# A change to a kernel

A Trainium2 kernel in raw Bass. Each change is traced through the code before it is run; then its result is given, and at the end why.

## The inputs

From the reference program:

~~~python
kernel_name = 'mk_perceiver_d1_seqx_r4_1ae3d5'
~~~

The reference program's inputs, by name, type and shape:

~~~text
x: float32 [2, 64, 256]
ctx_1024: float32 [2, 1024, 256]
L0_xattn_Wq: float32 [256, 1024]
L0_xattn_Wkv: float32 [256, 2048]
L0_xattn_null_key: float32 [64]
L0_xattn_null_value: float32 [64]
L0_xattn_Wout: float32 [1024, 256]
L0_xattn_bout: float32 [256]
L0_attn_Wq: float32 [256, 256]
L0_attn_Wk: float32 [256, 256]
L0_attn_Wv: float32 [256, 512]
L0_attn_Wg: float32 [256, 512]
L0_attn_Wgk1: float32 [256, 16]
L0_attn_Wgk2: float32 [16, 256]
L0_attn_bgk2: float32 [256]
L0_attn_Wo: float32 [512, 256]
L0_attn_g_norm_weight: float32 [128]
L0_ffn_wg: float32 [256, 8]
L0_ffn_fc1_w: float32 [8, 1024, 256]
L0_ffn_fc1_b: float32 [8, 1024]
L0_ffn_fc2_w: float32 [8, 1024, 256]
L0_ffn_fc2_b: float32 [8, 256]
L0_ffn_ln_gamma: float32 [256]
L0_ffn_ln_beta: float32 [256]
~~~

## The kernel

This version passes the check below. Parts that the changes do not touch are left out, as marked.

~~~python
from contextlib import ExitStack
import numpy as np
import concourse.bass as bass
from concourse import mybir
F32 = mybir.dt.float32
F32R = mybir.dt.float32r
U32 = mybir.dt.uint32
ALU = mybir.AluOpType
ACT = mybir.ActivationFunctionType
AX = mybir.AxisListType
P = 128
B, S, D = 2, 64, 256
NK = 1024
# ... lines 14 to 26 stand in the diff
GATE_NORM = 16.0
E, FH = 8, 1024
FC = FH // P
N_TOK = B * S
CAP = 2 * int(1.25 * ((N_TOK + E - 1) // E))
SLOTS = 64
# ... lines 33 to 39 stand in the diff
    t = np.arange(P)
    c[:, C_EYE:C_EYE + P] = np.eye(P)
# ... lines 42 to 49 stand in the diff
        cols = t[right]
        same = block[:, None] == block[None, cols]
        c[:, C_MASK + n * 64:C_MASK + (n + 1) * 64] = same & ~right[:, None]
        u, at = t[:, None], t[None, :]
        in_right = (u >= edge[None, :]) & (u <= at)
# ... lines 55 to 58 left out
def block_kernel(nc, a, out):
    with ExitStack() as whole:
        def sem(name):
            return whole.enter_context(nc.semaphore(name))
        def alloc(stack, name, shape, dt=F32):
            return stack.enter_context(nc.sbuf_tensor(name, shape, dt))
        ps = whole.enter_context(nc.psum_tensor("ps", [P, 8, 512], F32))
        def keep(name, shape, dt=F32):
            return alloc(whole, name, shape, dt)
        const = keep("const", [P, C_WIDTH])
        eye = const[:, C_EYE:C_EYE + P]
# ... lines 70 to 77 stand in the diff
        xn = keep("xn", [P, D])
        xnT = keep("xnT", [P, DC, P])
        bout = keep("bout", [P, D])
        gamma = keep("gamma", [P, D])
        beta = keep("beta", [P, D])
        gnorm = keep("gnorm", [P, LDV])
        stat = keep("stat", [P, 4, 16])
# ... lines 85 to 87 left out
        w_lg = keep("w_lg", [P, DC, LH * LDV])
        w_lo = keep("w_lo", [P, LH, D])
        w_gk1 = keep("w_gk1", [P, DC, LR])
        w_gk2 = keep("w_gk2", [32, LH * LDK])
        w_route = keep("w_route", [P, DC, E])
# ... lines 93 to 127 stand in the diff
        for e in range(E):
            w1.append(keep(f"w1_{e}", [P, DC, FH]))
            w2.append(keep(f"w2_{e}", [P, FC, D]))
        lin = ExitStack()
        lqT = alloc(lin, "lqT", [P, 2, 2, P])
        lkT = alloc(lin, "lkT", [P, 2, P])
        lowT = alloc(lin, "lowT", [32, P])
        gate = alloc(lin, "gate", [P, 4, LH * LDK])
        lv = alloc(lin, "lv", [P, LH * LDV])
# ... lines 137 to 143 stand in the diff
        lstat = alloc(lin, "lstat", [P, 4, LH])
        lin.close()
        moe = whole
        rt = alloc(moe, "rt", [P, 16, 8])
# ... lines 148 to 152 left out
        xd = alloc(moe, "xd", [P, DC, E * SLOTS])
        hid = alloc(moe, "hid", [P, FH])
        hu = alloc(moe, "hu", [P, FC, 2, CAP])
        ht = alloc(moe, "ht", [P, FC, 2, CAP])
        hT = alloc(moe, "hT", [P, 2, FC, 2, SLOTS])
# ... lines 158 to 167 stand in the diff
        ld_small = sem("ld_small")
        ld_exp = [sem(f"ld_exp{e}") for e in range(E)]
        st_out = sem("st_out")
        dve_seq = sem("dve_seq")
        act_seq = sem("act_seq")
        var_ready = sem("var_ready")
        rstd_ready = sem("rstd_ready")
        xn_ready = sem("xn_ready")
# ... lines 176 to 181 stand in the diff
        nk_tanh = sem("nk_tanh")
        null_psum = sem("null_psum")
        null_ready = sem("null_ready")
        wk_high = sem("wk_high")
        wk_ready = sem("wk_ready")
        ctxT_high = sem("ctxT_high")
# ... lines 188 to 193 stand in the diff
        el_ready = sem("el_ready")
# ... lines 195 to 205 stand in the diff
        low_ready = sem("low_ready")
        logit_psum = sem("logit_psum")
        qk_psum = sem("qk_psum")
        qk_ready = sem("qk_ready")
# ... lines 210 to 224 left out
        lr_ready = sem("lr_ready")
# ... lines 226 to 250 left out
        out_ready = sem("out_ready")
        units = [(b, c, g) for b in range(B) for c in range(NC) for g in range(G)]
        NU = len(units)
        STEPS = NU * KT
# ... lines 255 to 260 stand in the diff
            def load_chunk(n):
                b, c = n // NC, n % NC
# ... lines 263 to 286 stand in the diff
            sp.dma_start(gnorm[:], rows("gnorm")).then_inc(ld_small, 16)
            sp.dma_start(b1[:], a["b1"]).then_inc(ld_small, 16)
            for e in range(E):
                half = SLOTS * (e % 2)
                sp.dma_start(b2[half:half + SLOTS, e // 2, :],
                             a["b2"][e:e + 1, :].broadcast_to([SLOTS, D])).then_inc(ld_small, 16)
            sp.dma_start(w_v[:], a["Wkv"][:, INNER:2 * INNER].rearrange("(c p) n -> p c n", p=P)).then_inc(ld_wv, 16)
            sp.dma_start(w_out[:], chunked("Wout")).then_inc(ld_wv, 16)
            load_chunk(2)
            sp.dma_start(w_lq[:], chunked("lWq")).then_inc(ld_lin, 16)
            sp.dma_start(w_lk[:], chunked("lWk")).then_inc(ld_lin, 16)
            sp.dma_start(w_lv[:], chunked("lWv")).then_inc(ld_lin, 16)
            sp.dma_start(w_lg[:], chunked("lWg")).then_inc(ld_lin, 16)
            sp.dma_start(w_lo[:], chunked("lWo")).then_inc(ld_lin, 16)
# ... lines 301 to 315 stand in the diff
                    sp.wait_ge(wo_psum, 1)
                sp.dma_start(w1[e][:], a["fc1T"][e].rearrange("(c p) n -> p c n", p=P)).then_inc(ld_exp[e], 16)
                sp.dma_start(w2[e][:], a["fc2"][e].rearrange("(c p) n -> p c n", p=P)).then_inc(ld_exp[e], 16)
            sp.wait_ge(out_ready, 1)
            sp.dma_start(out, fin[:, 2, :]).then_inc(st_out, 16)
# ... lines 321 to 343 stand in the diff
            def link(ins):
                seq[0] += 1
                ins.then_inc(act_seq, 1)
                act.wait_ge(act_seq, seq[0])
# ... lines 348 to 377 stand in the diff
                if s >= NE:
                    act.wait_ge(esum_ready, s - NE + 1)
                    act.wait_ge(mix_done, s - NE + 1)
                nc.scalar.activation(ex[:, r], ps[:, S_BANK + s % 2], ACT.Exp, scale=DH ** -0.5)
                nc.scalar.activation(ex_h[:, r], ps[:, S_BANK + s % 2], ACT.Exp, scale=DH ** -0.5).then_inc(e_ready, 1)
                if s + KT < STEPS:
# ... lines 384 to 391 stand in the diff
            link(nc.scalar.activation(gate[:, 0], ps[:, 3, 0:D], ACT.Abs))
            link(nc.scalar.activation(gate[:, 1], gate[:, 0], ACT.Exp, scale=-1.0))
            nc.scalar.activation(gate[:, 2], gate[:, 1], ACT.Ln, bias=1.0).then_inc(gln_ready, 1)
# ... lines 395 to 397 left out
            for pair in range(2):
                act.wait_ge(dec_psum, pair + 1)
                bank = (6, 2)[pair]
                src = ps[:, bank:bank + 2, :].rearrange("p a n -> p (a n)")[:, 0:NL * P]
                nc.scalar.activation(decay[:, pair].rearrange("p l t -> p (l t)"), src, ACT.Exp,
                                     scale=1.0 / GATE_NORM).then_inc(dec_ready, 1)
            act.wait_ge(g_psum, 1)
            nc.scalar.activation(silu[:, 0], ps[:, 5], ACT.Tanh, scale=0.5).then_inc(gtanh_ready, 1)
# ... lines 406 to 412 left out
            nc.scalar.activation(rt[:, 2], rt[:, 1], ACT.Exp, accum_out=rt[:, 3, 0:1]).then_inc(rexp_ready, 1)
            act.wait_ge(xd_psum, 2)
            copy(xd[:, 1], ps[:, 5], xd_ready)
            for n in range(E // 2):
# ... lines 417 to 421 left out
                for half in range(2):
# ... lines 423 to 425 left out
                    nc.scalar.activation(ht[:, 4 * half:4 * half + 4], hu[:, 4 * half:4 * half + 4], ACT.Tanh,
                                         scale=0.5).then_inc(ht_ready, 1)
# ... lines 428 to 431 left out
        def _(dve):
            V = nc.vector
            seq = [0]
            def link(ins):
                seq[0] += 1
                ins.then_inc(dve_seq, 1)
                dve.wait_ge(dve_seq, seq[0])
            def norm_stats(n, src):
                link(V.bn_stats(stat[:, n, 0:6], src))
                link(V.bn_aggr(stat[:, n, 6:8], stat[:, n, 0:6]))
                V.tensor_scalar(stat[:, n, 8:9], stat[:, n, 7:8], LN_EPS, None, ALU.add).then_inc(var_ready, 1)
            def normalise(n, dst, src):
                dve.wait_ge(rstd_ready, n + 1)
                return V.tensor_scalar(dst, src, stat[:, n, 6:7], stat[:, n, 9:10], ALU.subtract, ALU.mult)
# ... lines 446 to 495 stand in the diff
                r = s % NE
                dve.wait_ge(e_ready, s + 1)
# ... lines 498 to 537 stand in the diff
            for r in range(2):
                rows = slice(64 * r, 64 * r + 64)
                V.tensor_scalar(lqT[rows, :, r, :], qk[rows, 0], LDK ** -0.5, None, ALU.mult).then_inc(qk_ready, 1)
            V.tensor_copy(lkT[:], qk[:, 1]).then_inc(qk_ready, 1)
# ... lines 542 to 545 left out
            for pair in range(2):
                dve.wait_ge(dec_ready, pair + 1)
                V.tensor_tensor(kx[:, pair], decay[:, pair],
                                lkT[:, pair].unsqueeze(1).broadcast_to([P, NL, P]), ALU.mult).then_inc(kx_ready, 1)
                for n, half in enumerate(LEVELS):
# ... lines 551 to 558 stand in the diff
            for n, half in enumerate(LEVELS):
                dve.wait_ge(lev_psum, 2 + n // 2)
                src = ps[:, (1, 6, 7)[n // 2], 256 * (n % 2):256 * (n % 2) + 256].rearrange("p (h m l) -> p h m l", h=LH, l=half)
                mask = const[:, C_MASK + 64 * n:C_MASK + 64 * n + 64].bitcast(U32).rearrange("p (m l) -> p m l", l=half)
                mask = mask.unsqueeze(1).broadcast_to([P, LH, 64 // half, half])
# ... lines 564 to 572 left out
            V.scalar_tensor_tensor(out=lo[:, 1].rearrange("p (h d) -> p h d", d=LDV),
                                   in0=silu[:, 1].rearrange("p (h d) -> p h d", d=LDV), scalar=0.5,
                                   in1=gnorm[:].unsqueeze(1).broadcast_to([P, LH, LDV]), op0=ALU.mult,
                                   op1=ALU.mult).then_inc(v_ready, 1)
            dve.wait_ge(sq_ready, 1)
            link(V.tensor_reduce(lstat[:, 0], lo[:, 0].rearrange("p (h d) -> p h d", d=LDV), AX.X, ALU.add))
            V.tensor_scalar(lstat[:, 1], lstat[:, 0], 1.0 / LDV, LN_EPS, ALU.mult, ALU.add).then_inc(ms_ready, 1)
            dve.wait_ge(lr_ready, 1)
# ... lines 581 to 584 left out
            V.tensor_tensor(lo[:, 0], lo[:, 2], lo[:, 1], ALU.mult).then_inc(lo_ready, 1)
# ... lines 586 to 589 left out
            V.tensor_tensor(x2[:], x2[:], beta[:], ALU.add).then_inc(x2_ready, 1)
# ... lines 591 to 611 left out
            V.scalar_tensor_tensor(out=onehot[:], in0=slot_no, scalar=slot[1], in1=onehot[:], op0=ALU.is_equal,
                                   op1=ALU.add).then_inc(oh_ready, 1)
# ... lines 614 to 619 left out
            link(V.tensor_scalar(rt[:, 13, 0:2], rt[:, 11, 0:2], rt[:, 12, 2:3], None, ALU.mult))
            dve.wait_ge(xd_psum, 1)
            V.tensor_copy(xd[:, 0], ps[:, 3]).then_inc(xd_ready, 1)
            dve.wait_ge(oh_ready, 1)
            link(V.tensor_scalar(gated[:], slot_no, slot[0], rt[:, 13, 0:1], ALU.is_equal, ALU.mult))
# ... lines 625 to 631 stand in the diff
                    dve.wait_ge(hidT_psum, 2 * n + half + 1)
                    if n >= 1:
                        dve.wait_ge(hT_ready, 2 * (n - 1) + half + 1)
                    bias = b1[:, 2 * n:2 * n + 2, chunks].rearrange("p e c -> p c e").unsqueeze(3)
                    V.tensor_tensor(hu[:, chunks],
                                    ps[:, 6 + half].rearrange("p (c e s) -> p c e s", c=4, e=2)[:, :, :, 0:CAP],
                                    bias.broadcast_to([P, 4, 2, CAP]), ALU.add).then_inc(hu_ready, 1)
                for half in range(2):
# ... lines 640 to 643 left out
                    V.scalar_tensor_tensor(out=hT[:, n % 2, chunks, :, 0:CAP], in0=ht[:, chunks], scalar=1.0,
                                           in1=hu[:, chunks], op0=ALU.add, op1=ALU.mult).then_inc(hT_ready, 1)
            def rows_out(n):
# ... lines 647 to 649 left out
                V.scalar_tensor_tensor(out=ysb[:, n % 2], in0=ps[:, 2, 0:D], scalar=0.5, in1=b2[:, n],
                                       op0=ALU.mult, op1=ALU.add).then_inc(y_ready, 1)
# ... lines 652 to 660 left out
            dve.wait_ge(c_psum, E // 2)
# ... lines 662 to 666 left out
            V.tensor_tensor(fin[:, 2], fin[:, 0], x2[:], ALU.add).then_inc(out_ready, 1)
        @block.tensor
        def _(pe):
            MM = nc.tensor.matmul
# ... lines 671 to 675 left out
            def split_product(dst, lhs, rhs, start, stop):
                parts = [(0, 0), (0, 1), (1, 0)]
                for m, (i, j) in enumerate(parts):
# ... lines 679 to 706 stand in the diff
                b, c, g = units[u]
                n = b * NC + c
                pe.wait_ge(el_ready, s + 1)
                pe.wait_ge(ctx_ready, n + 1)
                if b == 1 and c == 0 and t == 0:
                    pe.wait_ge(mixT_ready, DC * (g + 1))
                for half in range(DC):
                    cols = slice(half * P, (half + 1) * P)
                    last = split_product(ps[:, mix_bank(half, g)], [x[:, n % 2, t, cols] for x in (ctx_h, ctx_l)],
# ... lines 716 to 760 stand in the diff
                for c in range(DC):
                    last = MM(ps[:, 1 + j // 4, (j % 4) * P:(j % 4 + 1) * P], w_q[:, c, j * P:(j + 1) * P],
# ... lines 763 to 770 stand in the diff
                last = MM(ps[0:H, 3, 0:P], null_kt[:, j], qT[:, j], start=j == 0, stop=j == NPAIR - 1)
# ... lines 772 to 801 stand in the diff
            for w, weight in enumerate((w_lq, w_lk)):
                for j in range(2):
                    for c in range(DC):
                        last = MM(ps[:, 1, (2 * w + j) * P:(2 * w + j + 1) * P], weight[:, c, j * P:(j + 1) * P],
# ... lines 806 to 808 left out
            MM(ps[:, 3, 0:LH * LDK], lowT[0:LR + 1], w_gk2[0:LR + 1], start=True, stop=True).then_inc(logit_psum, 1)
# ... lines 810 to 816 left out
            for pair in range(2):
                bank = (6, 2)[pair]
                lhs = gate[:, 3, pair * P:(pair + 1) * P]
                MM(ps[:, bank], lhs, const[:, C_DECAY:C_DECAY + 512], start=True, stop=True)
# ... lines 821 to 837 stand in the diff
            pe.wait_ge(v_ready, 1)
            for h in range(LH):
                last = MM(ps[:, 2, h * LDV:(h + 1) * LDV], att[:, h], lv[:, h * LDV:(h + 1) * LDV], start=True,
# ... lines 841 to 856 left out
            MM(ps[:, 2, 0:2 * E], strict, pick[:].rearrange("p k e -> p (k e)"), start=True, stop=False,
               skip_group_check=True)
            MM(ps[:, 2, E:2 * E], ones, pick[:, 0], start=False, stop=True, skip_group_check=True).then_inc(loc_psum, 1)
            pe.wait_ge(oh_ready, 1)
            for c in range(DC):
                MM(ps[:, (3, 5)[c]], xn[:, c * P:(c + 1) * P], onehot[:], start=True, stop=True).then_inc(xd_psum, 1)
# ... lines 863 to 893 left out
            def combine(n):
# ... lines 895 to 897 left out
                MM(ps[:, 4, 0:D], gatedT[:, n], ysb[:, n % 2], start=n == 0, stop=n == E // 2 - 1).then_inc(c_psum, 1)
# ... lines 899 to 924 left out
def kernel(**inputs):
# ... lines 926 to 935 left out
    null_k = np.zeros((P, NPAIR, H), np.float32)
    null_v = np.zeros((H, INNER), np.float32)
    for h in range(H):
        rows = slice(DH * (h % 2), DH * (h % 2) + DH)
# ... lines 940 to 952 left out
~~~

## The check

Each version is built for the chip and then run in the instruction-level simulator with its race detector on. The run must end, and the outputs must be finite and agree with the reference within bounds. A version can fail by a data race, a semaphore race, a deadlock, NaN or inf, wrong values, a read of memory that it has not written, or a refusal by the build. The simulator fills memory that was never written with NaN and refuses most reads of bytes that still belong to an earlier tile. The race detector takes semaphore waits and drains, with what follows from them, as order. Queue order serves between TensorE's matmuls and transposes, except in the row-tile case below; on another engine it does not order a compute instruction's write after an earlier compute instruction's read, whatever the distance. It also counts as data races, when nothing orders them, two engines on one PSUM bank and 32-partition quadrant, reads included; two matmuls from different row tiles of one tiling mode into one bank and quadrant; and two Pool instructions in which different Q7 cores both read or both write the same 16 partitions, the cores being counted from each operand's start partition. A wait on an engine's compute instruction covers its earlier compute instructions. Most reads of SBUF or PSUM bytes last written under another tensor's name are refused, padding included.

## Change 1, to the kernel above

~~~diff
--- before.py
+++ after.py
@@ -14,13 +14,14 @@
 H, DH = 16, 64
 INNER = H * DH
 DC = D // P
-CK = 512
+CK = 256
 NC = NK // CK
 KT = CK // P
 G = 2
 HG = H // G
 PG = HG // 2
 NPAIR = H // 2
+PK = PG // KT
 LH, LDK, LDV, LR = 4, 64, 128, 16
 LEVELS = [32, 16, 8, 4, 2, 1]
 NL = len(LEVELS)
@@ -33,7 +34,7 @@
 LN_EPS = 1e-5
 GATE_EPS = 1.1920929e-07
 assert B * S == P and CAP <= SLOTS
-C_EYE, C_STRICT, C_ONES, C_IOTA8, C_ROWONE, C_MASK, C_DECAY, C_SLOT = 0, 128, 256, 384, 392, 400, 784, 1552
+C_EYE, C_ONES, C_STRICT, C_IOTA8, C_MASK, C_DECAY, C_SLOT = 0, 128, 256, 384, 392, 776, 1544
 C_WIDTH = C_SLOT + E * SLOTS
 def shape_constants():
     c = np.zeros((P, C_WIDTH), np.float32)
@@ -42,8 +43,6 @@
     c[:, C_STRICT:C_STRICT + P] = t[:, None] < t[None, :]
     c[:, C_ONES:C_ONES + P] = 1.0
     c[:, C_IOTA8:C_IOTA8 + E] = np.arange(E)
-    c[:, C_ROWONE] = LN_EPS
-    c[:, C_ROWONE + 1] = -0.5
     for n, half in enumerate(LEVELS):
         block, right = t // (2 * half), t // half % 2 == 1
         edge = block * 2 * half + half
@@ -70,8 +69,8 @@
         strict = const[:, C_STRICT:C_STRICT + P]
         ones = const[:, C_ONES:C_ONES + P]
         iota8 = const[:, C_IOTA8:C_IOTA8 + E]
-        minus_half = const[:, C_ROWONE + 1:C_ROWONE + 2]
         slot_no = const[:, C_SLOT:C_SLOT + E * SLOTS]
+        minus_half = keep("minus_half", [P, LH])
         x0 = keep("x0", [P, D])
         x1 = keep("x1", [P, D])
         x2 = keep("x2", [P, D])
@@ -93,35 +92,38 @@
         b1 = keep("b1", [P, E, FC])
         b2 = keep("b2", [P, E // 2, D])
         attn_a = ExitStack()
+        w_k_stage = alloc(attn_a, "w_k_stage", [P, G, DC, INNER // G])
+        stage_t = alloc(attn_a, "stage_t", [P, 2, DC, CK])
+        stage_n = alloc(attn_a, "stage_n", [P, 2, KT, D])
+        w_k_h = alloc(attn_a, "w_k_h", [P, G, DC, INNER // G], F32R)
+        w_k_l = alloc(attn_a, "w_k_l", [P, G, DC, INNER // G], F32R)
         ctxT_h = alloc(attn_a, "ctxT_h", [P, 2, DC, CK], F32R)
         ctxT_l = alloc(attn_a, "ctxT_l", [P, 2, DC, CK], F32R)
-        w_k_h = alloc(attn_a, "w_k_h", [P, DC, INNER], F32R)
-        w_k_l = alloc(attn_a, "w_k_l", [P, DC, INNER], F32R)
-        stage_t = alloc(attn_a, "stage_t", [P, 2, DC, CK])
-        stage_n = alloc(attn_a, "stage_n", [P, 2, KT, D])
-        keys = alloc(attn_a, "keys", [P, 2 * PG, CK])
+        keys = alloc(attn_a, "keys", [P, 2, PK, CK])
+        keys_h = alloc(attn_a, "keys_h", [P, 2, PG, CK], F32R)
+        keys_l = alloc(attn_a, "keys_l", [P, 2, PG, CK], F32R)
         ctx_h = alloc(attn_a, "ctx_h", [P, 2, KT, D], F32R)
         ctx_l = alloc(attn_a, "ctx_l", [P, 2, KT, D], F32R)
         NE = 4
-        ex = alloc(attn_a, "ex", [P, NE, CK])
-        ex_h = alloc(attn_a, "ex_h", [P, NE, CK], F32R)
-        ex_l = alloc(attn_a, "ex_l", [P, NE, CK], F32R)
-        q_blk = alloc(attn_a, "q_blk", [P, NPAIR, B, P])
+        ex = alloc(attn_a, "ex", [P, NE, 512])
+        ex_h = alloc(attn_a, "ex_h", [P, NE, 512], F32R)
+        ex_l = alloc(attn_a, "ex_l", [P, NE, 512], F32R)
+        q_h = alloc(attn_a, "q_h", [P, NPAIR, B, P], F32R)
+        q_l = alloc(attn_a, "q_l", [P, NPAIR, B, P], F32R)
+        alloc(attn_a, "unused", [P, 1024])
         attn_b = ExitStack()
         w_v = alloc(attn_b, "w_v", [P, DC, INNER])
         w_out = alloc(attn_b, "w_out", [P, FC, D])
         mixT = alloc(attn_b, "mixT", [P, DC, H, B, S])
         ex_sum = alloc(attn_b, "ex_sum", [P, H, B, S])
         w_q = mixT[:, 0].rearrange("p h b s -> p (h b s)").rearrange("p (c n) -> p c n", c=DC)
-        null_v = alloc(attn_b, "null_v", [H, INNER])
+        null_v = alloc(attn_b, "null_v", [P, INNER])
         null_k = alloc(attn_b, "null_k", [P, NPAIR, H])
         null_kt = alloc(attn_b, "null_kt", [P, NPAIR, H])
-        null_ex = alloc(attn_b, "null_ex", [H, P])
+        null_ex = alloc(attn_b, "null_ex", [P, P])
         qT = alloc(attn_b, "qT", [P, NPAIR, P])
-        mixed = alloc(attn_b, "mixed", [P, INNER])
         mixedT = alloc(attn_b, "mixedT", [P, FC, P])
-        den = alloc(attn_b, "den", [P, H])
-        w_k_stage = keys[:, 2 * PG - 4:2 * PG, :].rearrange("p (g c) n -> p g c n", g=G)
+        share = alloc(attn_b, "share", [P, G, PG, P])
         attn_b.close()
         attn_a.close()
         w1, w2 = [], []
@@ -137,7 +139,7 @@
         silu = alloc(lin, "silu", [P, 2, LH * LDV])
         decay = alloc(lin, "decay", [P, 2, NL, P])
         kx = alloc(lin, "kx", [P, 2, NL, P])
-        qx = alloc(lin, "qx", [P, 2, 2, NL, 64])
+        qx = alloc(lin, "qx", [P, 2, NL, 2, 64])
         att = alloc(lin, "att", [P, LH, P])
         lo = alloc(lin, "lo", [P, 3, LH * LDV])
         loT = alloc(lin, "loT", [P, LH, P])
@@ -158,10 +160,15 @@
         ysb = alloc(moe, "ysb", [P, 2, D])
         fin = alloc(moe, "fin", [P, 3, D])
         ld_x = sem("ld_x")
+        ld_eye = sem("ld_eye")
         ld_const = sem("ld_const")
+        ld_row = sem("ld_row")
+        half_ready = sem("half_ready")
+        q_high = sem("q_high")
         ld_wq = sem("ld_wq")
-        ld_wk = [sem(f"ld_wk{g}") for g in range(G)]
+        ld_wk = [[sem(f"ld_wk{g}{d}") for d in range(DC)] for g in range(G)]
         ld_ctx = [sem(f"ld_ctx{n}") for n in range(B * NC)]
+        ld_ctxT = [sem(f"ld_ctxT{n}") for n in range(B * NC)]
         ld_null = sem("ld_null")
         ld_wv = sem("ld_wv")
         ld_lin = sem("ld_lin")
@@ -176,6 +183,7 @@
         xnT_psum = sem("xnT_psum")
         xnT_ready = sem("xnT_ready")
         zero_ready = sem("zero_ready")
+        zero_ql = sem("zero_ql")
         q_psum = sem("q_psum")
         q_tanh = sem("q_tanh")
         q_ready = sem("q_ready")
@@ -188,6 +196,7 @@
         ctxT_ready = sem("ctxT_ready")
         ctx_ready = sem("ctx_ready")
         k_psum = sem("k_psum")
+        k_tanh = sem("k_tanh")
         k_ready = sem("k_ready")
         s_psum = sem("s_psum")
         e_ready = sem("e_ready")
@@ -195,11 +204,10 @@
         esum_ready = sem("esum_ready")
         mix_done = sem("mix_done")
         mixT_ready = sem("mixT_ready")
+        mixT_half = sem("mixT_half")
         den_psum = sem("den_psum")
         o_psum = sem("o_psum")
         o_ready = sem("o_ready")
-        oT_psum = sem("oT_psum")
-        oT_ready = sem("oT_ready")
         wo_psum = sem("wo_psum")
         x1_ready = sem("x1_ready")
         low_psum = sem("low_psum")
@@ -255,6 +263,10 @@
         def mix_bank(half, g):
             return 2 * half + g
         K_BANK, S_BANK = 4, 6
+        def den_bank(g):
+            return (4, 6)[g]
+        def value_bank(g):
+            return (5, 7)[g]
         block = whole.enter_context(nc.Block())
         @block.sync
         def _(sp):
@@ -263,24 +275,29 @@
                 if n >= 2:
                     sp.wait_ge(ctx_ready, n - 1)
                 cols = slice(b * NK + c * CK, b * NK + (c + 1) * CK)
-                sp.dma_start(stage_t[:, n % 2], a["ctxT"][:, cols].rearrange("(c p) n -> p c n", p=P)).then_inc(ld_ctx[n], 16)
-                sp.dma_start(stage_n[:, n % 2], a["ctx"][cols, :].rearrange("(t p) d -> p t d", p=P)).then_inc(ld_ctx[n], 16)
+                sp.dma_start(stage_t[:, n % 2], a["ctxT"][:, cols].rearrange("(c p) n -> p c n", p=P)).then_inc(ld_ctxT[n], 16)
+                if n:
+                    sp.dma_start(stage_n[:, n % 2], a["ctx"][cols, :].rearrange("(t p) d -> p t d", p=P)).then_inc(ld_ctx[n], 16)
             def load_wk(g):
-                sp.dma_start(w_k_stage[:, g],
-                             a["Wkv"][:, g * 512:(g + 1) * 512].rearrange("(c p) n -> p c n", p=P)).then_inc(ld_wk[g], 16)
+                for d in range(DC):
+                    sp.dma_start(w_k_stage[:, g, d],
+                                 a["Wkv"][d * P:(d + 1) * P, g * 512:(g + 1) * 512]).then_inc(ld_wk[g][d], 16)
             def chunked(name, p=P):
                 return a[name].rearrange("(c p) n -> p c n", p=p)
             def rows(name, n=P):
                 return a[name].rearrange("(o d) -> o d", o=1).broadcast_to([n, a[name].shape[0]])
             sp.dma_start(x0[:], a["x"]).then_inc(ld_x, 16)
+            sp.dma_start(const[:, 0:C_STRICT], a["const"][:, 0:C_STRICT]).then_inc(ld_eye, 16)
+            load_chunk(0)
             load_wk(0)
-            sp.dma_start(const[:], a["const"]).then_inc(ld_const, 16)
-            load_chunk(0)
             sp.dma_start(w_q, chunked("Wq")).then_inc(ld_wq, 16)
+            sp.dma_start(null_k[:], a["null_k"]).then_inc(ld_null, 16)
+            sp.dma_start(stage_n[:, 0], a["ctx"][0:CK, :].rearrange("(t p) d -> p t d", p=P)).then_inc(ld_ctx[0], 16)
             load_wk(1)
-            sp.dma_start(null_v[:], a["null_v"]).then_inc(ld_null, 16)
-            sp.dma_start(null_k[:], a["null_k"]).then_inc(ld_null, 16)
             load_chunk(1)
+            sp.wait_ge(zero_ready, 3)
+            sp.dma_start(null_v[0:H], a["null_v"]).then_inc(ld_null, 16)
+            sp.dma_start(const[:, C_STRICT:], a["const"][:, C_STRICT:]).then_inc(ld_const, 16)
             sp.dma_start(bout[:], rows("bout")).then_inc(ld_small, 16)
             sp.dma_start(gamma[:], rows("gamma")).then_inc(ld_small, 16)
             sp.dma_start(beta[:], rows("beta")).then_inc(ld_small, 16)
@@ -301,15 +318,14 @@
             sp.dma_start(w_gk1[:], chunked("Wgk1")).then_inc(ld_lin, 16)
             sp.dma_start(w_gk2[0:LR + 1], a["Wgk2b"]).then_inc(ld_lin, 16)
             sp.dma_start(w_route[:], chunked("wg")).then_inc(ld_lin, 16)
-            load_chunk(3)
+            for n in range(3, B * NC):
+                load_chunk(n)
             for e in range(E):
                 if e == 0:
+                    sp.wait_ge(ctx_ready, B * NC)
+                if e == 1:
                     sp.wait_ge(k_psum, STEPS)
                 if e == 2:
-                    sp.wait_ge(ctx_ready, B * NC)
-                if e == 3:
-                    sp.wait_ge(s_psum, STEPS)
-                if e == 4:
                     sp.wait_ge(mix_done, STEPS)
                     sp.wait_ge(esum_ready, STEPS)
                 if e == 7:
@@ -321,23 +337,26 @@
             sp.wait_ge(st_out, 16)
         @block.gpsimd
         def _(pool):
-            nc.gpsimd.memset(q_blk[:], 0.0).then_inc(zero_ready, 1)
-            pool.wait_ge(ld_const, 16)
+            nc.gpsimd.memset(minus_half[:], -0.5).then_inc(half_ready, 1)
+            pool.wait_ge(half_ready, 1)
             for n in range(3):
                 pool.wait_ge(var_ready, n + 1)
-                nc.gpsimd.tensor_tensor(stat[:, n, 9:10], stat[:, n, 8:9], minus_half, ALU.pow).then_inc(rstd_ready, 1)
+                nc.gpsimd.tensor_tensor(stat[:, n, 9:10], stat[:, n, 8:9], minus_half[:, 0:1], ALU.pow).then_inc(rstd_ready, 1)
                 if n == 0:
+                    nc.gpsimd.memset(q_h[:], 0.0).then_inc(zero_ready, 1)
+                    nc.gpsimd.memset(null_ex[:], 0.0).then_inc(zero_ready, 1)
+                    nc.gpsimd.memset(null_v[:], 0.0).then_inc(zero_ready, 1)
+                    nc.gpsimd.memset(ex_sum[:], 0.0).then_inc(zero_ready, 1)
                     pool.wait_ge(wo_psum, 1)
                     nc.gpsimd.memset(lowT[:], 1.0).then_inc(zero_ready, 1)
                     nc.gpsimd.memset(lqT[:], 0.0).then_inc(zero_ready, 1)
                 if n == 1:
                     pool.wait_ge(ms_ready, 1)
-                    nc.gpsimd.tensor_tensor(lstat[:, 2], lstat[:, 1], minus_half.broadcast_to([P, LH]),
-                                            ALU.pow).then_inc(lr_ready, 1)
+                    nc.gpsimd.tensor_tensor(lstat[:, 2], lstat[:, 1], minus_half[:], ALU.pow).then_inc(lr_ready, 1)
                     pool.wait_ge(lw_psum, 1)
                     nc.gpsimd.memset(hT[:], 0.0).then_inc(zero_ready, 1)
             pool.wait_ge(var_ready, 4)
-            nc.gpsimd.tensor_tensor(stat[:, 3, 9:10], stat[:, 3, 8:9], minus_half, ALU.pow).then_inc(rstd_ready, 1)
+            nc.gpsimd.tensor_tensor(stat[:, 3, 9:10], stat[:, 3, 8:9], minus_half[:, 0:1], ALU.pow).then_inc(rstd_ready, 1)
         @block.scalar
         def _(act):
             seq = [0]
@@ -348,30 +367,43 @@
             def copy(dst, src, done):
                 nc.scalar.activation(dst, src, ACT.Copy).then_inc(done, 1)
             def split_wk(g):
-                act.wait_ge(ld_wk[g], 16)
-                copy(w_k_h[:, :, g * 512:(g + 1) * 512], w_k_stage[:, g], wk_high)
+                for d in range(DC):
+                    act.wait_ge(ld_wk[g][d], 16)
+                    copy(w_k_h[:, g, d], w_k_stage[:, g, d], wk_high)
             def keys_tanh(kp):
-                u = kp // PG
+                u, i = divmod(kp, KT)
                 act.wait_ge(k_psum, kp + 1)
-                if kp == PG:
-                    act.wait_ge(wk_ready, G)
+                if kp >= 2:
+                    act.wait_ge(k_ready, kp - 1)
                 if u >= 2:
                     act.wait_ge(s_psum, KT * (u - 1))
-                nc.scalar.activation(keys[:, kp % (2 * PG)], ps[:, K_BANK + kp % 2], ACT.Tanh).then_inc(k_ready, 1)
+                src = ps[:, K_BANK + kp % 2].rearrange("p (j n) -> p j n", j=PK)
+                nc.scalar.activation(keys[:, kp % 2], src, ACT.Tanh)
+                nc.scalar.activation(keys_h[:, u % 2, PK * i:PK * (i + 1)], src, ACT.Tanh).then_inc(k_tanh, 1)
+            act.wait_ge(ld_ctxT[0], 16)
+            copy(ctxT_h[:, 0], stage_t[:, 0], ctxT_high)
             split_wk(0)
-            act.wait_ge(ld_ctx[0], 32)
-            copy(ctxT_h[:, 0], stage_t[:, 0], ctxT_high)
-            split_wk(1)
-            act.wait_ge(ld_null, 32)
+            act.wait_ge(ld_null, 16)
             nc.scalar.activation(null_kt[:], null_k[:], ACT.Tanh).then_inc(nk_tanh, 1)
+            keys_tanh(0)
             for j in range(2):
                 act.wait_ge(q_psum, j + 1)
-                nc.scalar.activation(qT[:, 4 * j:4 * j + 4], ps[:, 1 + j].rearrange("p (j t) -> p j t", t=P),
-                                     ACT.Tanh).then_inc(q_tanh, 1)
-                for kp in range(2 * j, 2 * j + 2):
-                    keys_tanh(kp)
+                src = ps[:, 1 + j].rearrange("p (j t) -> p j t", t=P)
+                nc.scalar.activation(qT[:, 4 * j:4 * j + 4], src, ACT.Tanh).then_inc(q_tanh, 1)
+                if j == 0:
+                    act.wait_ge(zero_ready, 1)
+                for r in range(2):
+                    rows = slice(64 * r, 64 * r + 64)
+                    nc.scalar.activation(q_h[rows, 4 * j:4 * j + 4, :, S * r:S * r + S],
+                                         src[rows].rearrange("p j (b q) -> p j b q", b=B), ACT.Tanh).then_inc(q_high, 1)
+            split_wk(1)
+            keys_tanh(1)
+            act.wait_ge(zero_ready, 2)
             act.wait_ge(null_psum, 1)
-            nc.scalar.activation(null_ex[:], ps[0:H, 3, 0:P], ACT.Exp, scale=DH ** -0.5).then_inc(null_ready, 1)
+            nc.scalar.activation(null_ex[0:H], ps[0:H, 3, 0:P], ACT.Exp, scale=DH ** -0.5).then_inc(null_ready, 1)
+            act.wait_ge(null_ready, 1)
+            act.wait_ge(zero_ready, 4)
+            act.dma_start(ex_sum[0:1].rearrange("o h b q -> o h (b q)"), null_ex[0:H].unsqueeze(0)).then_inc(ld_row, 16)
             for s in range(STEPS):
                 act.wait_ge(s_psum, s + 1)
                 r = s % NE
@@ -384,8 +416,9 @@
                     keys_tanh(s + KT)
             act.preload_act_table_set("natural_log_exp_and_others")
             for g in range(G):
-                act.wait_ge(oT_psum, g + 1)
-                copy(mixedT[:, 4 * g:4 * g + 4], ps[:, 0].rearrange("p (c t) -> p c t", t=P), oT_ready)
+                act.wait_ge(mix_done, STEPS - (G - 1 - g) * KT)
+                copy(mixT[:, 1, HG * g:HG * (g + 1), B - 1, :],
+                     ps[:, mix_bank(1, g)].rearrange("p (h q) -> p h q", q=S), mixT_half)
             act.wait_ge(xnT_psum, 2)
             copy(xnT[:], ps[:, 0, 0:DC * P].rearrange("p (c t) -> p c t", c=DC), xnT_ready)
             act.wait_ge(logit_psum, 1)
@@ -446,50 +479,60 @@
             def low_part(dst, full, high):
                 return V.tensor_tensor(dst, full, high.bitcast(F32), ALU.subtract)
             def split_wk(g):
-                dve.wait_ge(wk_high, g + 1)
-                cols = slice(g * 512, (g + 1) * 512)
-                low_part(w_k_l[:, :, cols], w_k_stage[:, g], w_k_h[:, :, cols]).then_inc(wk_ready, 1)
+                for d in range(DC):
+                    dve.wait_ge(wk_high, DC * g + d + 1)
+                    low_part(w_k_l[:, g, d], w_k_stage[:, g, d], w_k_h[:, g, d]).then_inc(wk_ready, 1)
             def split_ctxT(n):
                 r = n % 2
                 if n == 0:
                     dve.wait_ge(ctxT_high, 1)
                 else:
-                    dve.wait_ge(ld_ctx[n], 32)
+                    dve.wait_ge(ld_ctxT[n], 16)
                     if n >= 2:
-                        dve.wait_ge(k_psum, G * PG * (n - 1))
+                        dve.wait_ge(k_psum, G * KT * (n - 1))
                     link(V.tensor_copy(ctxT_h[:, r], stage_t[:, r]))
                 low_part(ctxT_l[:, r], stage_t[:, r], ctxT_h[:, r]).then_inc(ctxT_ready, 1)
             def split_ctx(n):
                 r = n % 2
-                dve.wait_ge(ld_ctx[n], 32)
+                dve.wait_ge(ld_ctx[n], 16)
                 if n >= 2:
                     dve.wait_ge(mix_done, G * KT * (n - 1))
                 link(V.tensor_copy(ctx_h[:, r], stage_n[:, r]))
                 low_part(ctx_l[:, r], stage_n[:, r], ctx_h[:, r]).then_inc(ctx_ready, 1)
-            def evacuate(u):
+            def split_keys(kp):
+                u, i = divmod(kp, KT)
+                dve.wait_ge(k_tanh, kp + 1)
+                if u >= 2:
+                    dve.wait_ge(s_psum, KT * (u - 1))
+                pairs = slice(PK * i, PK * (i + 1))
+                low_part(keys_l[:, u % 2, pairs], keys[:, kp % 2], keys_h[:, u % 2, pairs]).then_inc(k_ready, 1)
+            def evacuate(u, halves=DC):
                 b, c, g = units[u]
                 dve.wait_ge(mix_done, KT * (u + 1))
-                for half in range(DC):
+                for half in range(halves):
                     V.tensor_copy(mixT[:, half, HG * g:HG * (g + 1), b, :],
                                   ps[:, mix_bank(half, g)].rearrange("p (h q) -> p h q", q=S)).then_inc(mixT_ready, 1)
+            V.memset(q_l[:], 0.0).then_inc(zero_ql, 1)
             dve.wait_ge(ld_x, 16)
             norm_stats(0, x0[:])
             normalise(0, xn[:], x0[:]).then_inc(xn_ready, 1)
+            split_ctxT(0)
             split_wk(0)
-            split_ctxT(0)
             dve.wait_ge(xnT_psum, 1)
             V.tensor_copy(xnT[:], ps[:, 0, 0:DC * P].rearrange("p (c t) -> p c t", c=DC)).then_inc(xnT_ready, 1)
-            split_wk(1)
+            split_keys(0)
+            dve.wait_ge(zero_ql, 1)
             for j in range(2):
-                dve.wait_ge(q_tanh, j + 1)
-                dve.wait_ge(zero_ready, 1)
                 for r in range(2):
-                    V.tensor_copy(q_blk[64 * r:64 * r + 64, 4 * j:4 * j + 4, :, S * r:S * r + S],
-                                  qT[64 * r:64 * r + 64, 4 * j:4 * j + 4].rearrange("p j (b q) -> p j b q", b=B)
-                                  ).then_inc(q_ready, 1)
+                    rows, cols = slice(64 * r, 64 * r + 64), slice(S * r, S * r + S)
+                    dve.wait_ge(q_high, 2 * j + r + 1)
+                    low_part(q_l[rows, 4 * j:4 * j + 4, :, cols],
+                             qT[rows, 4 * j:4 * j + 4].rearrange("p j (b q) -> p j b q", b=B),
+                             q_h[rows, 4 * j:4 * j + 4, :, cols]).then_inc(q_ready, 1)
+                if j == 0:
+                    split_wk(1)
+            split_keys(1)
             split_ctx(0)
-            dve.wait_ge(ld_small, 16 * (5 + E))
-            V.tensor_tensor(x1[:], x0[:], bout[:], ALU.add).then_inc(x1_ready, 1)
             for s in range(STEPS):
                 u, t = divmod(s, KT)
                 b, c, g = units[u]
@@ -498,40 +541,42 @@
                 if s >= NE:
                     dve.wait_ge(mix_done, s - NE + 1)
                 low_part(ex_l[:, r], ex[:, r], ex_h[:, r]).then_inc(el_ready, 1)
+                if s + KT < STEPS:
+                    split_keys(s + KT)
                 total = ex_sum[:, HG * g:HG * (g + 1), b, :]
                 tile = ex[:, r].rearrange("p (h q) -> p h q", q=S)
-                if c == 0 and t == 0:
-                    V.tensor_copy(total, tile).then_inc(esum_ready, 1)
+                if s == 0:
+                    dve.wait_ge(ld_row, 16)
                 else:
                     dve.wait_ge(esum_ready, s)
-                    V.tensor_tensor(total, total, tile, ALU.add).then_inc(esum_ready, 1)
+                V.tensor_tensor(total, total, tile, ALU.add).then_inc(esum_ready, 1)
                 n = b * NC + c
-                if g == 0 and n + 1 < B * NC:
-                    if t == 1:
+                if t == 0 and n + 1 < B * NC:
+                    if g == 0:
                         split_ctxT(n + 1)
-                if g == 1 and n + 1 < B * NC and t == 2:
-                    split_ctx(n + 1)
-                if t == 2 and u >= 1 and units[u - 1][1] == NC - 1:
-                    evacuate(u - 1)
+                    else:
+                        split_ctx(n + 1)
+                if t == 0 and u >= 2 and units[u - 2][1] == NC - 1:
+                    evacuate(u - 2)
             def finish_group(g):
                 dve.wait_ge(den_psum, g + 1)
-                cols = slice(HG * g, HG * (g + 1))
-                bank = (5, 6)[g]
-                link(V.reciprocal(den[:, cols], ps[:, bank, 0:HG]))
+                link(V.reciprocal(share[:, g], ps[:, den_bank(g)].rearrange("p (j t) -> p j t", t=P)))
                 dve.wait_ge(o_psum, g + 1)
-                V.tensor_tensor(mixed[:, 512 * g:512 * (g + 1)].rearrange("p (h d) -> p h d", d=DH),
-                                ps[:, K_BANK + g].rearrange("p (h d) -> p h d", d=DH),
-                                den[:, cols].unsqueeze(2).broadcast_to([P, HG, DH]), ALU.mult).then_inc(o_ready, 1)
+                V.tensor_tensor(mixedT[:, PG * g:PG * (g + 1)], ps[:, value_bank(g)].rearrange("p (j t) -> p j t", t=P),
+                                share[:, g], ALU.mult).then_inc(o_ready, 1)
+            evacuate(NU - 2, 1)
             finish_group(0)
-            evacuate(NU - 1)
+            evacuate(NU - 1, 1)
+            dve.wait_ge(ld_small, 16 * (5 + E))
+            V.tensor_tensor(x1[:], x0[:], bout[:], ALU.add).then_inc(x1_ready, 1)
             finish_group(1)
             dve.wait_ge(wo_psum, 1)
             dve.wait_ge(x1_ready, 1)
-            link(V.tensor_tensor(x1[:], x1[:], ps[:, 1, 0:D], ALU.add))
+            link(V.tensor_tensor(x1[:], x1[:], ps[:, 2, 0:D], ALU.add))
             norm_stats(1, x1[:])
             normalise(1, xn[:], x1[:]).then_inc(xn_ready, 1)
             dve.wait_ge(low_psum, 1)
-            dve.wait_ge(zero_ready, 3)
+            dve.wait_ge(zero_ready, 6)
             V.tensor_copy(lowT[0:LR], ps[0:LR, 2, 0:P]).then_inc(low_ready, 1)
             dve.wait_ge(qk_psum, 1)
             qk = ps[:, 1].rearrange("p (w j t) -> p w j t", w=2, j=2)
@@ -551,8 +596,9 @@
                     right = lqT[:, pair].rearrange("p r (m w l) -> p r m w l", w=2, l=half)[:, :, :, 1, :]
                     dec = decay[:, pair, n].rearrange("p (m w l) -> p m w l", w=2, l=half)[:, :, 1, :]
                     dec = dec.unsqueeze(1).broadcast_to([P, 2, 64 // half, half])
-                    V.tensor_tensor(qx[:, pair, :, n].rearrange("p r (m l) -> p r m l", l=half), right, dec,
+                    V.tensor_tensor(qx[:, pair, n].rearrange("p r (m l) -> p r m l", l=half), right, dec,
                                     ALU.mult).then_inc(qx_ready, 1)
+            dve.wait_ge(ld_const, 16)
             dve.wait_ge(lev_psum, 1)
             link(V.tensor_tensor(att[:], ps[:, 0].rearrange("p (h t) -> p h t", t=P),
                                  eye.unsqueeze(1).broadcast_to([P, LH, P]), ALU.mult))
@@ -625,7 +671,7 @@
             dve.wait_ge(xd_psum, 2)
             link(V.tensor_scalar(onehot[:], slot_no, slot[1], rt[:, 13, 1:2], ALU.is_equal, ALU.mult))
             V.tensor_tensor(gated[:], gated[:], onehot[:], ALU.add).then_inc(gated_ready, 1)
-            dve.wait_ge(zero_ready, 4)
+            dve.wait_ge(zero_ready, 7)
             def bias_and_silu(n):
                 for half in range(2):
                     chunks = slice(4 * half, 4 * half + 4)
@@ -679,28 +725,30 @@
                     last = MM(dst, lhs[i], rhs[j], start=start and m == 0, stop=stop and m == len(parts) - 1)
                 return last
             def project_keys(kp):
-                u, j = divmod(kp, PG)
+                u, i = divmod(kp, KT)
                 b, c, g = units[u]
                 n = b * NC + c
                 pe.wait_ge(ctxT_ready, n + 1)
-                pe.wait_ge(wk_ready, g + 1)
+                pe.wait_ge(wk_ready, DC * (g + 1))
                 if kp >= 2:
-                    pe.wait_ge(k_ready, kp - 1)
-                cols = slice((g * PG + j) * P, (g * PG + j + 1) * P)
-                for d in range(DC):
-                    last = split_product(ps[:, K_BANK + kp % 2], [w[:, d, cols] for w in (w_k_h, w_k_l)],
-                                         [x[:, n % 2, d, :] for x in (ctxT_h, ctxT_l)], d == 0, d == DC - 1)
+                    pe.wait_ge(k_tanh, kp - 1)
+                for j in range(PK):
+                    cols = slice((PK * i + j) * P, (PK * i + j + 1) * P)
+                    for d in range(DC):
+                        last = split_product(ps[:, K_BANK + kp % 2, j * CK:(j + 1) * CK],
+                                             [w[:, g, d, cols] for w in (w_k_h, w_k_l)],
+                                             [x[:, n % 2, d, :] for x in (ctxT_h, ctxT_l)], d == 0, d == DC - 1)
                 last.then_inc(k_psum, 1)
             def scores(s):
                 u, t = divmod(s, KT)
                 b, c, g = units[u]
-                pe.wait_ge(k_ready, PG * (u + 1))
+                pe.wait_ge(k_ready, KT * (u + 1))
                 if s >= 2:
                     pe.wait_ge(e_ready, s - 1)
                 for j in range(PG):
-                    last = MM(ps[:, S_BANK + s % 2, j * P:(j + 1) * P],
-                              keys[:, PG * (u % 2) + j, t * P:(t + 1) * P], q_blk[:, g * PG + j, b, :],
-                              start=True, stop=True)
+                    last = split_product(ps[:, S_BANK + s % 2, j * P:(j + 1) * P],
+                                         [k[:, u % 2, j, t * P:(t + 1) * P] for k in (keys_h, keys_l)],
+                                         [q[:, g * PG + j, b, :] for q in (q_h, q_l)], True, True)
                 last.then_inc(s_psum, 1)
             def weighted_sum(s):
                 u, t = divmod(s, KT)
@@ -716,45 +764,40 @@
                                          [x[:, s % NE, :] for x in (ex_h, ex_l)], c == 0 and t == 0,
                                          c == NC - 1 and t == KT - 1)
                 last.then_inc(mix_done, 1)
-            def denominators(g, bank):
+            def denominators(g):
                 pe.wait_ge(esum_ready, STEPS - (G - 1 - g) * KT)
-                heads = range(HG * g, HG * (g + 1))
-                MM(ps[:, bank, 0:HG], null_ex[:], eye[0:H, HG * g:HG * (g + 1)], start=True, stop=False,
-                   skip_group_check=True)
-                for n, h in enumerate(heads):
-                    last = MM(ps[:, bank, n:n + 1], ex_sum[:, h].rearrange("p b q -> p (b q)"), ones[:, 0:1],
-                              start=False, stop=n == HG - 1, skip_group_check=True)
+                for j in range(PG):
+                    for r in range(2):
+                        h = HG * g + 2 * j + r
+                        last = MM(ps[64 * r:64 * r + 64, den_bank(g), j * P:(j + 1) * P], ones[:, 0:DH],
+                                  ex_sum[:, h].rearrange("p b q -> p (b q)"), start=True, stop=True)
                 last.then_inc(den_psum, 1)
             def null_values(g):
-                MM(ps[:, K_BANK + g], null_ex[:], null_v[:, 512 * g:512 * (g + 1)], start=True, stop=False,
-                   skip_group_check=True)
+                for j in range(PG):
+                    MM(ps[:, value_bank(g), j * P:(j + 1) * P], null_v[:, (PG * g + j) * P:(PG * g + j + 1) * P],
+                       null_ex[:], start=j == 0, stop=False, skip_group_check=True)
             def values(g):
-                pe.wait_ge(mixT_ready, DC * (G + g + 1))
+                pe.wait_ge(mixT_ready, 2 * DC + g + 1)
+                pe.wait_ge(mixT_half, g + 1)
                 pe.wait_ge(ld_wv, 32)
-                for n, h in enumerate(range(HG * g, HG * (g + 1))):
+                for j in range(PG):
                     for half in range(DC):
-                        last = MM(ps[:, K_BANK + g, n * DH:(n + 1) * DH],
-                                  mixT[:, half, h].rearrange("p b q -> p (b q)"), w_v[:, half, h * DH:(h + 1) * DH],
-                                  start=False, stop=n == HG - 1 and half == DC - 1, skip_group_check=True)
+                        for r in range(2):
+                            h = HG * g + 2 * j + r
+                            last = MM(ps[64 * r:64 * r + 64, value_bank(g), j * P:(j + 1) * P],
+                                      w_v[:, half, h * DH:(h + 1) * DH],
+                                      mixT[:, half, h].rearrange("p b q -> p (b q)"), start=False,
+                                      stop=j == PG - 1 and half == DC - 1, skip_group_check=True)
                 last.then_inc(o_psum, 1)
-            def transpose_mixed(g):
+            def output(g):
                 pe.wait_ge(o_ready, g + 1)
-                if g:
-                    pe.wait_ge(oT_ready, g)
-                for n in range(4):
-                    last = nc.tensor.transpose(ps[:, 0, n * P:(n + 1) * P],
-                                               mixed[:, 512 * g + n * P:512 * g + (n + 1) * P], eye)
-                last.then_inc(oT_psum, 1)
-            def output(g):
-                pe.wait_ge(oT_ready, g + 1)
                 for n in range(4 * g, 4 * g + 4):
-                    last = MM(ps[:, 1, 0:D], mixedT[:, n], w_out[:, n], start=n == 0, stop=n == FC - 1)
+                    last = MM(ps[:, 2, 0:D], mixedT[:, n], w_out[:, n], start=n == 0, stop=n == FC - 1)
                 if g == G - 1:
                     last.then_inc(wo_psum, 1)
-            pe.wait_ge(ld_const, 16)
+            pe.wait_ge(ld_eye, 16)
             transpose_xn(0)
             project_keys(0)
-            project_keys(1)
             pe.wait_ge(xnT_ready, 1)
             pe.wait_ge(ld_wq, 16)
             for j in range(NPAIR):
@@ -763,8 +806,7 @@
                               xnT[:, c], start=c == 0, stop=c == DC - 1)
                 if j % 4 == 3:
                     last.then_inc(q_psum, 1)
-            project_keys(2)
-            project_keys(3)
+            project_keys(1)
             pe.wait_ge(q_tanh, 2)
             pe.wait_ge(nk_tanh, 1)
             for j in range(NPAIR):
@@ -772,30 +814,31 @@
             last.then_inc(null_psum, 1)
             pe.wait_ge(q_ready, 4)
             LAG = 2
-            for s in range(STEPS + LAG):
+            for s in range(STEPS):
                 if s == LAG:
                     pe.wait_ge(null_ready, 1)
-                if s < STEPS:
-                    scores(s)
-                    if s + KT < STEPS:
-                        project_keys(s + KT)
+                scores(s)
+                if s + KT < STEPS:
+                    project_keys(s + KT)
                 if s >= LAG:
                     weighted_sum(s - LAG)
             pe.wait_ge(k_ready, STEPS)
-            denominators(0, 5)
+            denominators(0)
+            pe.wait_ge(ld_null, 32)
             null_values(0)
+            weighted_sum(STEPS - 2)
             values(0)
-            transpose_mixed(0)
-            pe.wait_ge(o_ready, 1)
-            denominators(1, 6)
+            weighted_sum(STEPS - 1)
+            pe.wait_ge(e_ready, STEPS)
+            denominators(1)
             null_values(1)
+            output(0)
             values(1)
-            output(0)
-            transpose_mixed(1)
             output(1)
             transpose_xn(1)
             pe.wait_ge(xnT_ready, 2)
             pe.wait_ge(ld_lin, 16 * 8)
+            pe.wait_ge(ld_const, 16)
             for c in range(DC):
                 last = MM(ps[0:LR, 2, 0:P], w_gk1[:, c], xnT[:, c], start=c == 0, stop=c == DC - 1)
             last.then_inc(low_psum, 1)
@@ -821,17 +864,17 @@
                 MM(ps[:, bank + 1, 0:NL * P - 512], lhs, const[:, C_DECAY + 512:C_DECAY + NL * P], start=True,
                    stop=True).then_inc(dec_psum, 1)
             pe.wait_ge(qk_ready, 3)
-            for h in range(LH):
-                last = MM(ps[:, 0, h * P:(h + 1) * P], lkT[:, h // 2], lqT[:, h // 2, h % 2], start=True, stop=True)
+            for pair in range(2):
+                last = MM(ps[:, 0, 2 * pair * P:2 * (pair + 1) * P], lkT[:, pair], lqT[:, pair], start=True, stop=True)
             last.then_inc(lev_psum, 1)
             pe.wait_ge(kx_ready, 2)
             pe.wait_ge(dec_ready, 2)
             for n in range(NL):
                 pe.wait_ge(qx_ready, NL + n + 1)
-                for h in range(LH):
-                    at = 256 * (n % 2) + 64 * h
-                    last = MM(ps[:, (1, 6, 7)[n // 2], at:at + 64], kx[:, h // 2, n], qx[:, h // 2, h % 2, n],
-                              start=True, stop=True)
+                for pair in range(2):
+                    at = 256 * (n % 2) + 128 * pair
+                    last = MM(ps[:, (1, 6, 7)[n // 2], at:at + 128], kx[:, pair, n], qx[:, pair, n], start=True,
+                              stop=True)
                 if n % 2:
                     last.then_inc(lev_psum, 1)
             pe.wait_ge(att_ready, 1)
~~~

### Trace

1. Hunks, in order.
 - Constants: CK 256, hence NC 4, KT 2, NU 16, STEPS 32, PK 2. The const columns move (C_STRICT 256, C_MASK 392, C_DECAY 776, C_SLOT 1544), and `minus_half` becomes its own tensor.
 - Buffers: `attn_a` reordered, with `keys_h/l`, `q_h/l` and `unused`. `attn_b` gains `share`, loses `mixed` and `den`, and `null_v`/`null_ex` grow to 128 rows. `qx` is reordered.
 - Semaphores: `ld_eye`, `ld_row`, `half_ready`, `q_high`, `ld_wk[g][d]`, `ld_ctxT`, `zero_ql`, `k_tanh`, `mixT_half`; the `oT` pair goes.
 - SP: new load order; `ld_null` is fed at two separate places; expert waits move.
 - Pool: memsets of `q_h`, `null_ex`, `null_v`, `ex_sum`.
 - ACT: split `wk`, keys and q; a DMA of `null_ex` into `ex_sum`; copies of `mixT` halves.
 - DVE: `split_keys`, new q split, softmax sums, `share`.
 - PE: keys and scores by split products, denominators and values transposed, output in bank 2, level matmuls per pair.

2. Const columns. C_ONES ends at 256 = C_STRICT, so `const[:, 0:C_STRICT]` covers eye and ones. C_IOTA8 384+8 = 392, mask 392+384 = 776, decay 776+768 = 1544. PE uses of eye/ones follow `ld_eye`; decay follows `pe.wait_ge(ld_const, 16)`; DVE masks follow `dve.wait_ge(ld_const, 16)`. Closed.

3. Space, `attn_a` per partition: w_k_stage 8192, stage_t 4096, stage_n 4096 (16384); w_k_h/l 16384; ctxT_h/l 8192, keys 4096, keys_h/l 16384, ctx_h/l 8192, ex ×3 24576, q_h/l 16384, unused 4096. The total is 114688 = 7·16384, which equals the old `attn_a` total. `attn_b` changes by −4096 (mixed), −64 (den), +4096 (share). const shrinks 32 bytes and `minus_half` adds 16. Growth is negative, so space closes.

4. Expert overlays, 16384 each. w1/w2 of e0 cover exactly the stages, guarded by `ctx_ready` 8. e1 covers w_k_h/l, guarded by `k_psum` 32. e2 to e6 cover the rest, guarded by `mix_done` and `esum_ready` 32. e7 lands on w_v and w_out, guarded by `wo_psum`. Each last reader precedes its wait. Closed.

5. Keys. ACT writes `keys[:, kp % 2]` after `k_ready` kp−1, so split kp−2 has read that slot. Writes to `keys_h[u % 2]` wait `s_psum` 2(u−1), which ends the scores of u−2. PE reuses bank 4+kp%2 after `k_tanh` kp−1. Trip s=0: PE issues scores(0) and project(2); ACT does exp(0) and tanh(2); DVE does el(0) and split_keys(2). Trip s=16: kp 18, u 9, `s_psum` 16, met by scores(15). The last projection is at s=29. No cycle.

6. Context. `split_ctxT(n+1)` runs at s=4n and waits `k_psum` 4n; its first user is project(4n+4) at s=4n+2. `split_ctx(n+1)` at s=4n+2 waits `mix_done` 4n. SP's `load_chunk(n)` waits `ctx_ready` n−1. Closed.

7. q. `q_h` is cleared by Pool (`zero_ready` 1) before ACT fills the blocks; `q_l` is cleared by DVE and waited on through `zero_ql`. `q_high` 2j+r+1 also covers the earlier qT write on ACT. PE's `q_ready` 4 carries all of it. Closed.

8. Does `zero_ready` still count right? Pool increments it for q_h 1, null_ex 2, null_v 3, ex_sum 4, lowT 5, lqT 6, hT 7. Waits of 1, 2, 3, 4, 6 and 7 match.

9. Loads of the null operands. SP issues
 `sp.dma_start(null_k[:], a["null_k"]).then_inc(ld_null, 16)`
 then stage_n, load_wk(1), load_chunk(1), `sp.wait_ge(zero_ready, 3)`, and
 `sp.dma_start(null_v[0:H], a["null_v"]).then_inc(ld_null, 16)`.
 ACT runs `act.wait_ge(ld_null, 16)` before reading `null_k`; PE later waits 32. Can the ACT wait be met by increments other than those of null_k? That requires null_v to be issued while null_k may still be in flight.

10. What orders SP's second issue? Only `zero_ready` 3, from Pool's third memset after `var_ready` 1, which comes from `ld_x` and the first statistics. Nothing in that chain waits on `ld_null` or `nk_tanh`, and `load_chunk(1)` has no wait (n < 2). So the two DMAs may be in flight together, both adding to `ld_null`. Neither issue order nor sharing the SP queue orders completion: the Trainium skill (DMA page) says a DMA's sixteen increments come from engines that finish independently, and that two DMAs in flight on one semaphore can satisfy a count before the first has landed. The wait of 16 is therefore ambiguous: part of null_k plus part of null_v meets it. The earlier version waited 32, the full total. Other printed load waits take a full total or a dedicated semaphore (`ld_wk[g][d]`, `ld_ctxT[n]`, `ld_wv` 32, `ld_lin` 128). This one does not close: a semaphore race.

11. The ACT DMA `act.dma_start(ex_sum[0:1]..., null_ex[0:H].unsqueeze(0))`. Source dims are 1, 16 partitions, 128, so the partition step lies behind a size-1 leading dim. The DMA page warns that later dims stepping whole partitions mis-address on the chip. Whether the size-1 dim is dropped, or how the simulator reads it, is not settled by the printed lines. It is a second, uncertain risk. Its ordering is sound: `null_ready` 1 and `zero_ready` 4 before it, `ld_row` 16 in DVE at s=0.

12. Sums and mix banks. `evacuate(u-2)` at u=8 and 9 gives `mixT_ready` 2 and 4 in time for PE's weighted_sum(16) and (18), issued at s=18 and 20. At the end, evacuate(14,1) needs `mix_done` 30, met by weighted_sum(29) in the last trip. values(0) waits `mixT_ready` 5 and `mixT_half` 1; values(1) waits 6 and 2. DVE reads banks 0 and 1, ACT banks 2 and 3; weighted_sum(30) and (31) write banks 1 and 3, which are read only after `mix_done` 32. Closed.

13. Denominators and values. Bank 4 follows `k_ready` 32, bank 6 follows `e_ready` 32. Outputs at partitions 0 and 64 are column tiles, all with K = 128, not different row tiles. In the value bank, `start=j == 0` clears bits once; later null products overwrite clear columns, and the halves then add. null_ex and null_v rows 16 to 127 are zero. Output in bank 2 follows `mixT_half`. Closed.

14. Levels. `qx[:, pair, n]` is contiguous [2, 64], giving 128 columns at 256(n%2)+128·pair, the same layout as 64·h. Closed.

15. Weighing: banks, overlays and loop waits hold. The shared `ld_null` with a partial wait of 16 holds on no ordering and is met early, before the main loop. The `ex_sum` row DMA comes later and is uncertain. The forecast is a semaphore race on `ld_null`.

Verdict before the run: it fails with a semaphore race (chance of passing: 17 in 100).

### Result

The version was refused by the build.

~~~text
AssertionError: memset: ap has dtype dt.float32r, which MEMSET cannot write (the compiler back end fails NEFF generation with NCC_IXCG864, an ISA check); memset a float32 bitcast of the access pattern instead, ap.bitcast(dt.float32), which fills it with the constant's float32 bits (a float32r matmul truncates the low 12 mantissa bits of whatever the tile holds)
  line 993, in kernel: block_kernel(nc, a, out)
  line 338, in block_kernel: @block.gpsimd
  line 346, in _: nc.gpsimd.memset(q_h[:], 0.0).then_inc(zero_ready, 1)
~~~

## Trying a fix

The build refuses line 346, `nc.gpsimd.memset(q_h[:], 0.0)`, because the access pattern is dt.float32r, which MEMSET cannot write. Change 1 set this off: the old `q_blk` was allocated with the default `F32`, but its replacements `q_h` and `q_l` are allocated as `F32R`, and the clearing memset kept the tensor's own dtype. Step 7 of the trace follows the order of these clears and does not look at their dtype. The vector engine has the same slip in `V.memset(q_l[:], 0.0)`; the block functions are traced in turn, so only the first is named. The other printed memsets write `F32` tensors. A repair can clear the same bytes through a float32 view. Zero is the same word in both dtypes. Bitcasting at the two memsets leaves the allocations, the activation writes and the split products in `F32R`, as the change intends; retyping the tensors would not.

~~~diff
--- before.py
+++ after.py
@@ -344,5 +344,5 @@
                 nc.gpsimd.tensor_tensor(stat[:, n, 9:10], stat[:, n, 8:9], minus_half[:, 0:1], ALU.pow).then_inc(rstd_ready, 1)
                 if n == 0:
-                    nc.gpsimd.memset(q_h[:], 0.0).then_inc(zero_ready, 1)
+                    nc.gpsimd.memset(q_h[:].bitcast(F32), 0.0).then_inc(zero_ready, 1)
                     nc.gpsimd.memset(null_ex[:], 0.0).then_inc(zero_ready, 1)
                     nc.gpsimd.memset(null_v[:], 0.0).then_inc(zero_ready, 1)
@@ -513,5 +513,5 @@
                     V.tensor_copy(mixT[:, half, HG * g:HG * (g + 1), b, :],
                                   ps[:, mix_bank(half, g)].rearrange("p (h q) -> p h q", q=S)).then_inc(mixT_ready, 1)
-            V.memset(q_l[:], 0.0).then_inc(zero_ql, 1)
+            V.memset(q_l[:].bitcast(F32), 0.0).then_inc(zero_ql, 1)
             dve.wait_ge(ld_x, 16)
             norm_stats(0, x0[:])
~~~

Both memsets then write float32, over the same bytes and with the same increments, so no count or space total moves and the refusal goes. The refusal hid whatever a run would show. Steps 9 and 10 still hold: `act.wait_ge(ld_null, 16)` can be met partly by the `null_v` load, which nothing orders after the wait or after `null_k`. The row DMA of step 11 is a further doubt. A semaphore race is the likelier outcome. Chance of passing: 27 in 100.

The patched version was refused by the build.

~~~text
ValueError: I-189: neuron-cc cannot compile the DMA traced at kernel.py:406. Its source access pattern on null_ex is [[1, 1], [128, 16], [1, 128]] ([step, count] in elements, after Bass reshaped it to match the other side), starting at element 0. Dim 0 has a step of 1, but dim 0 on SB visits partitions, which are 128 elements apart in this tensor. To stay inside one partition, make that partition dim 0 with a count of 1 and put the steps in later dims, for example tile[p : p + 1, :].rearrange("o (a b) -> o a b", b=...). To visit several partitions, step a multiple of 128 elements, or issue one DMA for each step of dim 0.
  line 994, in kernel: r = _run(nc, [feed], core_ids=[0])
~~~

### A second try, on top of the first

The dtype refusal is gone, so the first cause was right; a fault that it hid now shows. The source of kernel.py:406 is `null_ex[0:H].unsqueeze(0)`, in the only printed DMA that reads `null_ex`. The added size-1 dim puts [1, 1] first and the partition step [128, 16] second, where dim 0 alone may visit partitions; this is the doubt of step 11, now settled as a refusal. Change 1 added this DMA. A repair can bring sixteen partitions of 128 values into partition 0 of `ex_sum` with dim 0 as the partition on both sides. One DMA per head does so, as the message offers, and makes the `ld_row` total 16·H = 256. The race of step 10 on `ld_null` remains in the code: SP should wait for 16 before it issues the `null_v` load, so that the later increments follow the counted ones.

~~~diff
--- before.py
+++ after.py
@@ -297,4 +297,5 @@
             load_chunk(1)
             sp.wait_ge(zero_ready, 3)
+            sp.wait_ge(ld_null, 16)
             sp.dma_start(null_v[0:H], a["null_v"]).then_inc(ld_null, 16)
             sp.dma_start(const[:, C_STRICT:], a["const"][:, C_STRICT:]).then_inc(ld_const, 16)
@@ -404,5 +405,6 @@
             act.wait_ge(null_ready, 1)
             act.wait_ge(zero_ready, 4)
-            act.dma_start(ex_sum[0:1].rearrange("o h b q -> o h (b q)"), null_ex[0:H].unsqueeze(0)).then_inc(ld_row, 16)
+            for h in range(H):
+                act.dma_start(ex_sum[0:1, h].rearrange("o b q -> o (b q)"), null_ex[h:h + 1]).then_inc(ld_row, 16)
             for s in range(STEPS):
                 act.wait_ge(s_psum, s + 1)
@@ -547,5 +549,5 @@
                 tile = ex[:, r].rearrange("p (h q) -> p h q", q=S)
                 if s == 0:
-                    dve.wait_ge(ld_row, 16)
+                    dve.wait_ge(ld_row, 16 * H)
                 else:
                     dve.wait_ge(esum_ready, s)
~~~

Each row DMA has one partition on each side, and sixteen of them write disjoint rows of partition 0 after `zero_ready` 4. DVE waits for the full 256, so no partial count is used. SP's new wait needs only the `null_k` load, issued earlier with no wait between, so it adds no cycle. The remaining risks are a limit on the count of 256 and a fault that the two refusals hid, since nothing has been simulated yet. Chance of passing: 66 in 100.

The patched version passed the check.

The run confirms that the two bitcasts, the row DMAs with their count of 256 and SP's wait pass together; the patched version was not run on a chip. The patch cures both refusals. No run tested the `ld_null` wait alone, so that race is not proven. The wait gives up the overlap of the two null loads and holds back SP's later loads; a separate semaphore for `null_v` would not. One DMA becomes sixteen. "issued earlier with no wait between" is false: `sp.wait_ge(zero_ready, 3)` stands between.

## Why change 1 failed

The first rule comes from the build's message: MEMSET may not write a float32r operand, while a float32 view of the same bytes is allowed. Before the change the default type of `q_blk` protected the clear.

The second fault has its own rule, from the second message and the Trainium skill's DMA page: on the SBUF side of a DMA, dim 0 alone visits partitions, and a size-1 dim put in front does not hide the partition step behind it. The version before the change had no such DMA; it brought the null terms in through a matmul on `null_ex`.

On a chip. The build refuses this version, so no program exists and nothing reaches a chip.

The trace in hindsight. Step 7 went wrong. It says "`q_h` is cleared by Pool (`zero_ready` 1) before ACT fills the blocks; `q_l` is cleared by DVE" and checks only the order. It assumed that a memset may write whatever type the tile has. The printed code showed F32R in both new allocations, and `low_part` already uses `high.bitcast(F32)`, a sign that F32R operands need care.

Step 11 saw the second fault and left it as an uncertain risk. The second build refused exactly that access pattern, so the doubt deserved more weight.

Step 10's `ld_null` finding, given as the forecast, was never run alone: two refusals came first, and the patched version already carried the added wait. By the rule for counted waits it holds, since the increments of `null_v` were ordered neither after the wait nor after those of `null_k`. Step 15 ranked a race first although a build refusal precedes any run.

To carry over. When a change turns a tensor from float32 to float32r, check each instruction that writes it for a type it may write; a memset may not write it as float32r, and a float32 bitcast serves. When it adds a DMA on SBUF, check that dim 0 is the partition on each SBUF side.
